# A change to a kernel

A Trainium2 kernel in raw Bass. Each change is traced through the code before it is run; then its result is given, and at the end why.

## The kernel

This version passes the check below. Parts that the changes do not touch are left out, as marked.

~~~python
from contextlib import ExitStack
import concourse.bass as bass
from concourse import mybir
ALU = mybir.AluOpType
ACT = mybir.ActivationFunctionType
AX = mybir.AxisListType
F32 = mybir.dt.float32
F16 = mybir.dt.float16
BF16 = mybir.dt.bfloat16
I32 = mybir.dt.int32
P = 128
STEPS = 12
DT = 6.0 / STEPS
# ... lines 14 to 17 left out
CHAINS = 16
BIG = 2.0 ** 16
CH = 512
ds = bass.ds
def wait(eng, sem, value):
    if not (isinstance(value, int) and value <= 0):
        eng.wait_ge(sem, value)
class Chain:
    def __init__(self, eng, sem, base=0):
        self.eng, self.sem, self.base, self.n = eng, sem, base, 0
    def __call__(self, ins):
# ... lines 29 to 34 stand in the diff
    HID = W1.shape[1]
    KT = -(-N // P)
    LASTK = N - (KT - 1) * P
    NF = N // CH
    TAIL = N - NF * CH
    TPC = CH // P
    ROUNDS = -(-E // (P * CHAINS))
    EC = ROUNDS * CHAINS
# ... lines 43 to 45 left out
    B = KT * J
    BS = B + B % 2
    SLOTS = B * CAP
    SETS = CHAINS // 4
    NCH = NF + 1
    PW = KT * 2 * D
# ... lines 52 to 57 stand in the diff
            return dram[NF * CH:N, :]
        return dram[ds(j * CH, CH), :].rearrange("(a p) d -> p a d", p=P)
    with ExitStack() as ctx:
        def sb(name, shape, dt=F32):
            return ctx.enter_context(nc.sbuf_tensor(name, shape, dt))
        def sem(name):
            return ctx.enter_context(nc.semaphore(name))
        adj = sb("adj", [P, KT * N + KT * N % 2], F16)
        parts = sb("parts", [P, 2 * PW], F16)
        state = sb("state", [P, KT * P])
# ... lines 68 to 83 stand in the diff
        decay = sb("decay", [P, 2])
        bound = sb("bound", [P, STEPS + 1])
# ... lines 86 to 93 stand in the diff
            def carve(n, view=None):
                words = n if dt == F32 else n + n % 2
                start, at[0] = at[0], at[0] + words
                assert at[0] <= limit
# ... lines 98 to 103 left out
        psum = ctx.enter_context(nc.psum_tensor("psum", [P, 8, CH], F32))
        ps = [psum[:, i, :] for i in range(8)]
# ... lines 106 to 110 left out
        tri, eye, big, negbig = (carve_f16(P).bitcast(BF16) for _ in range(4))
# ... lines 112 to 118 left out
        x_all = adj[:, EC * BS:EC * BS + 2 * KT * D].bitcast(F32).rearrange("p (k d) -> p k d", k=KT)
# ... lines 120 to 123 left out
        ratio = src_w
        rank_by_chain = rank.rearrange("p (q r) -> p q r", r=ROUNDS)
        hidden_f16 = hidden[:, :, :].rearrange("p a n -> p (a n)").bitcast(F16)
        scratch_f16, diff_f16, agg_f16 = (v[:, :].bitcast(F16) for v in (scratch, diff, agg))
# ... lines 128 to 134 stand in the diff
        mid_oh = [hidden_f16[:, i * WJE:i * WJE + WJ] for i in range(4)] + [scratch_f16[:, i * WJE:i * WJE + WJ] for i in range(2)] + \
                 [diff_f16[:, 0:WJ]]
        src_oh = [agg_f16[:, i * P:(i + 1) * P] for i in range(RING7)]
        s_edges, s_w, s_fill, s_iota, s_id, s_const = (sem("s_edges"), sem("s_w"), sem("s_fill"), sem("s_iota"),
                                                       sem("s_id"), sem("s_const"))
        s_cd, s_w0t, s_codes = sem("s_cd"), sem("s_w0t"), sem("s_codes")
        s_tri, s_xall = sem("s_tri"), sem("s_xall")
        PROWS = E // EC
        with nc.Block() as block:
            @block.sync
            def _(sp):
                sp.wait_ge(s_fill, 2)
                for dram, tile in ((src, src_i), (dst, dst_i)):
                    sp.dma_start(tile[0:PROWS, :], dram[0:PROWS * EC].rearrange("(p c) -> p c", c=EC)).then_inc(s_edges, 16)
                sp.dma_start(x_all[:, 0:KT - 1, :], x[0:(KT - 1) * P, :].rearrange("(k p) d -> p k d", p=P))\
                    .then_inc(s_xall, 16)
                sp.wait_ge(s_fill, 3)
# ... lines 152 to 159 stand in the diff
                    sp.dma_start(b2_col[:, :], b2.rearrange("(p a) -> p a", a=1)).then_inc(s_w, 16)
                    sp.dma_start(b_in_col[:, :], b_in.rearrange("(p a) -> p a", a=1)).then_inc(s_w, 16)
                    sp.dma_start(decay[:, 0:1], clearance.rearrange("(a n) -> a n", a=1).broadcast_to([P, 1])).then_inc(s_w, 16)
            @block.gpsimd
            def _(pool):
                pool.memset(src_i, -P * (KT + 1)).then_inc(s_fill, 1)
                pool.memset(dst_i, 0).then_inc(s_fill, 1)
                pool.memset(x_all[:, KT - 1, :], 0.0).then_inc(s_fill, 1)
# ... lines 168 to 176 left out
                pool.affine_select(out=tri, in_=tri, compare_op=ALU.is_ge, fill=0.0, base=-1,
                                   pattern=[[1, P]], channel_multiplier=-1).then_inc(s_tri, 1)
            @block.vector
# ... lines 180 to 186 stand in the diff
                link(nc.vector.tensor_scalar(mid, rank, -(J - 1) / 2.0, 1.0 / J, ALU.add, ALU.mult))
                link(nc.vector.tensor_scalar(mid, mid, 1.5 * 2.0 ** 23, -1.5 * 2.0 ** 23, ALU.add, ALU.add))
                link(nc.vector.scalar_tensor_tensor(rank, mid, -float(J), rank, ALU.mult, ALU.add))
                link(nc.vector.tensor_scalar(mid, mid, 1.0, None, ALU.add))
                link(nc.vector.tensor_scalar(code_i, src_i, P - 1, None, ALU.bitwise_and))
# ... lines 192 to 195 left out
                dve.wait_ge(s_w, 9 * 16)
# ... lines 197 to 211 left out
            def _(pe):
                pe.wait_ge(s_w, 9 * 16)
                pe.wait_ge(s_const, 1)
                nc.tensor.transpose(ps[0][:, 0:D], agg[:, 0:D], ident[:, :]).then_inc(s_w0t, 1)
        s_boh, s_cnt, s_cntc, s_half, s_halfc, s_base, s_round, s_read = (
            sem("s_boh"), sem("s_cnt"), sem("s_cntc"), sem("s_half"), sem("s_halfc"), sem("s_base"), sem("s_round"),
            sem("s_read"))
        s_pos, s_flag, s_flagc = sem("s_pos"), sem("s_flag"), sem("s_flagc")
        pair_of = [psum[:, i, 0:2 * B].rearrange("p (q b) -> p q b", q=2) for i in range(8)]
# ... lines 221 to 227 stand in the diff
                    with dve.Fori(start, stop) as g:
                        for u in range(UNROLL):
# ... lines 230 to 235 stand in the diff
                newton(nc.vector.reciprocal(ln_inv, ln_root))
                newton(nc.vector.tensor_tensor(ln_tmp, ln_var, ln_inv, ALU.mult))
                newton(nc.vector.tensor_tensor(ln_tmp, ln_root, ln_tmp, ALU.add))
# ... lines 239 to 244 stand in the diff
                        rank_by_chain[:, 4 * s:4 * s + 4, ds(r, 1)].rearrange("p q o -> p (q o)"),
                        psum[:, 2 * s:2 * s + 2, 0:2 * B].rearrange("p i (q b) -> p i q b", q=2),
                        AX.X, ALU.max).then_inc(s_read, 1)
# ... lines 248 to 273 left out
            def _(pe):
                for i in range(CHAINS // 2):
                    for r in range(ROUNDS):
                        pe.wait_ge(s_boh, (2 * i + 1) * ROUNDS + r + 1)
                        last = nc.tensor.matmul(pair_of[i], eye, bucket_oh[:, 2 * i:2 * i + 2, r, 0:B],
# ... lines 279 to 281 left out
                for h in range(2):
                    for q in range(CHAINS // 2):
                        last = nc.tensor.matmul(ps[h][:, 0:B], eye, chain_n[:, h * (CHAINS // 2) + q, :],
# ... lines 285 to 295 left out
                def mark(s, r):
                    for i in (2 * s, 2 * s + 1):
                        last = nc.tensor.matmul(pair_of[i], big, chain_tiles(i, r), start=False, stop=True,
                                                skip_group_check=True)
                    last.then_inc(s_round, 1)
# ... lines 301 to 312 left out
                pe.wait_ge(s_read, SETS * ROUNDS)
                nc.tensor.matmul(ps[7][:, 0:1], all_ones, flag_bf16, start=True, stop=True).then_inc(s_flag, 1)
            @block.scalar
# ... lines 316 to 323 stand in the diff
                act.wait_ge(s_ln0, KT + 1)
                for k in range(KT):
# ... lines 326 to 333 stand in the diff
                act.wait_ge(s_ln0, 3 * KT + 2)
                nc.scalar.activation(ln_root, ln_var, ACT.Sqrt).then_inc(s_root0, 1)
                act.wait_ge(s_inv0, 1)
                for k in range(KT):
                    nc.scalar.activation(x_all[:, k, :], x_all[:, k, :], ACT.Relu, scale=ln_inv[:, k:k + 1])\
                        .then_inc(s_ln0, 1)
                act.wait_ge(s_ln0, 4 * KT + 2)
                nc.scalar.activation(ln_parts[:, :, 0, :], x_all, ACT.Copy).then_inc(s_hi0, 1)
                for i in range(CHAINS // 2):
                    act.wait_ge(s_cnt, i + 1)
                    nc.scalar.activation(chain_n[:, 2 * i:2 * i + 2, :], pair_of[i], ACT.Copy).then_inc(s_cntc, 1)
                for h in range(2):
                    act.wait_ge(s_half, h + 1)
                    nc.scalar.activation(half_n[:, h, :], ps[h][:, 0:B], ACT.Copy).then_inc(s_halfc, 1)
            @block.gpsimd
            def _(pool):
                pool.wait_ge(s_hi0, 1)
                nc.gpsimd.tensor_tensor(ln_parts[:, :, 1, :], x_all, ln_parts[:, :, 0, :], ALU.subtract)
        s_soh, s_sused, s_slow, s_smid = sem("s_soh"), sem("s_sused"), sem("s_slow"), sem("s_smid")
        CUT = [(0, SLOTS // 2), (SLOTS // 2, SLOTS)]
        with nc.Block() as block:
            @block.vector
            def _(dve):
                with dve.Fori(0, EC // RING) as g:
                    for u in range(RING):
                        dve.wait_ge(s_sused, g * RING + u + 1)
                        c = g * RING + u
                        nc.vector.tensor_scalar(row_low[u], iota_row, rank[:, ds(c, 1)], low[:, ds(c, 1)],
                                                ALU.is_equal, ALU.mult).then_inc(s_slow, 1)
                        nc.vector.tensor_scalar(slot_oh[u], iota_slot, code[:, ds(c, 1)], None, ALU.is_equal)\
                            .then_inc(s_soh, 1)
                dve.wait_ge(s_sused, RING + EC)
                for h in range(2):
                    for i, (a, b) in enumerate(CUT):
                        nc.vector.tensor_copy(table[:, h, a:b], ps[2 * h + i][:, 0:b - a])
            @block.tensor
            def _(pe):
                pe.sem_inc(s_sused, RING)
                def products(g, first=False, final=False):
                    for u in range(RING):
                        pe.wait_ge(s_soh, g * RING + u + 1)
                        for h, rows in ((0, row_low), (1, row_mid)):
                            if h == 1:
                                pe.wait_ge(s_smid, g * RING + u + 1)
                            for i, (a, b) in enumerate(CUT):
                                last = nc.tensor.matmul(ps[2 * h + i][:, 0:b - a], rows[u], slot_oh[u][:, a:b],
# ... lines 380 to 386 left out
            def _(act):
                with act.Fori(0, EC // RING) as g:
                    for u in range(RING):
                        act.wait_ge(s_slow, g * RING + u + 1)
                        nc.scalar.activation(row_mid[u], row_low[u], ACT.Copy, scale=ratio[:, ds(g * RING + u, 1)])\
                            .then_inc(s_smid, 1)
# ... lines 393 to 396 left out
            def _(dve):
                with dve.Fori(0, KT) as k:
                    for i in range(TPK):
                        dve.wait_ge(s_mused, k * TPK + i + 1)
                        nc.vector.tensor_scalar(mid_oh[i % J], iota_mid1, table[:, 1, ds(k * TPK + i, 1)], None,
                                                ALU.is_equal)
                        nc.vector.tensor_scalar(src_oh[i % J], iota_src1, table[:, 0, ds(k * TPK + i, 1)], None,
                                                ALU.is_equal).then_inc(s_moh, 1)
            @block.tensor
            def _(pe):
                pe.sem_inc(s_mused, J)
                with pe.Fori(0, KT) as k:
                    for i in range(TPK):
                        j = i // CAP
                        if i % CAP == 0:
                            pe.wait_ge(s_bankfree, k * J + j + 1)
                        pe.wait_ge(s_moh, k * TPK + i + 1)
                        ins = nc.tensor.matmul(ps[j][:, 0:WJ], src_oh[i % J], mid_oh[i % J],
                                               start=(i % CAP == 0), stop=(i % CAP == CAP - 1))
                        ins.then_inc(s_mused, 1)
            @block.scalar
            def _(act):
                act.sem_inc(s_bankfree, J)
                with act.Fori(0, KT) as k:
                    for j in range(J):
                        act.wait_ge(s_mused, k * TPK + (j + 1) * CAP + J)
                        wj = (N - j + J - 1) // J
                        nc.scalar.activation(adj[:, ds(k * N + j, wj, J)], ps[j][:, 0:wj], ACT.Copy)\
                            .then_inc(s_bankfree, 1)
# ... lines 426 to 439 left out
            def _(sp):
                with overflowed(sp):
                    sp.dma_start(ln_dram[:, :], parts[:, PW:2 * PW]).then_inc(g_saved, 16)
                    sp.wait_ge(g_fill, 2)
                    for dram, tile in ((src, src_g), (dst, dst_g)):
                        sp.dma_start(tile[0:PROWS, :], dram[0:PROWS * EC].rearrange("(p c) -> p c", c=EC))\
                            .then_inc(g_edges, 16)
                    sp.wait_ge(s_evac, 1 + KT)
                    sp.wait_ge(g_saved, 16)
                    sp.dma_start(parts[:, PW:2 * PW], ln_dram[:, :]).then_inc(g_back, 16)
                    sp.wait_ge(g_back, 16)
            @block.gpsimd
            def _(pool):
                with overflowed(pool):
                    pool.memset(src_g, -1).then_inc(g_fill, 1)
                    pool.memset(dst_g, 0).then_inc(g_fill, 1)
                    pool.wait_ge(g_saved, 16)
                    pool.iota(iota_dst, [[1, N]], base=-(N // 2), channel_multiplier=0,
                              allow_small_or_imprecise_dtypes=True).then_inc(g_iota, 1)
                    pool.iota(iota_g, [[1, P]], base=0, channel_multiplier=0,
                              allow_small_or_imprecise_dtypes=True).then_inc(g_iota, 1)
# ... lines 461 to 506 left out
        def width(j):
            return TAIL if isinstance(j, int) and j == NF else CH
# ... lines 509 to 526 left out
        def parity(t):
            if isinstance(t, int):
                return t % 2
            assert t.out_of_modulus % 2 == 0
            return t.guaranteed_mod_val % 2
        def part(t, k, h):
            return ds(parity(t) * PW + k * 2 * D + h * D, D)
        def parts4(t, j, h, a, p):
            v = parts[0:p, ds(parity(t) * PW + j * TPC * 2 * D, a * 2 * D)].rearrange("p (a h d) -> p a h d", a=a, h=2)
            return v[:, :, h, :]
        def tiled(t, a, p):
            return t[0:p, 0:a * D].rearrange("p (a d) -> p a d", a=a)
# ... lines 539 to 541 left out
        def aggregate(eng, bank, t, j, wait_parts=None, between=None):
            w = width(j)
            for k in range(KT):
                if wait_parts is not None:
                    wait_parts(k)
                for h in range(2):
                    last = nc.tensor.matmul(bank[:, 0:w], parts[:, part(t, k, h)], adj[:, ds(j * CH + k * N, w)],
# ... lines 549 to 558 left out
        s_ones = sem("s_ones")
        s_x1, s_ln, s_lnt, s_lntc, s_in, s_st, s_stt, s_hi, s_lo = (
            sem("s_x1"), sem("s_ln"), sem("s_lnt"), sem("s_lntc"), sem("s_in"), sem("s_st"), sem("s_stt"),
            sem("s_hi"), sem("s_lo"))
        x1_buf = diff
        lnt_buf = rdeg
        with nc.Block() as block:
            @block.sync
            def _(sp):
                for j in range(NCH):
                    a, p = (1, TAIL) if j == NF else (TPC, P)
                    wait(sp, s_x1, j)
                    sp.dma_start(tiled(x_buf, a, p) if j < NF else x_buf[0:p, 0:D], node_rows(x, j)).then_inc(s_xin1, 16)
                    sp.wait_ge(s_x1, j + 1)
                    sp.dma_start(node_rows(x1_dram, j), tiled(x1_buf, a, p) if j < NF else x1_buf[0:p, 0:D])\
                        .then_inc(s_x1out, 16)
                    if j < NF:
                        sp.wait_ge(s_rdeg, j + 1)
                        sp.dma_start(rdeg_dram[j], rdeg_buf).then_inc(s_rdegout, 16)
# ... lines 578 to 584 stand in the diff
            def _(pe):
                def degrees(j):
                    w = width(j)
                    if j == 0:
# ... lines 589 to 595 stand in the diff
                def product(j):
                    a, p = (1, TAIL) if j == NF else (TPC, P)
                    pe.wait_ge(s_sum, j + 1)
                    wait(pe, s_x1, j)
                    for i in range(a):
                        last = nc.tensor.matmul(ps[2][0:p, i * D:(i + 1) * D], agg[:, i * P:i * P + p], w0t[:, :],
                                                start=True, stop=True)
                    last.then_inc(s_y, 1)
                def normed_to_features(j):
# ... lines 605 to 607 left out
                    for i in range(a):
                        last = nc.tensor.transpose(ps[3][:, i * P:i * P + p], xc_buf[0:p, i * D:(i + 1) * D],
                                                   ident[0:p, 0:p])
                    last.then_inc(s_lnt, 1)
# ... lines 612 to 616 left out
                def state_to_nodes(j):
# ... lines 618 to 622 left out
                    for i in range(a):
                        last = nc.tensor.transpose(ps[5][:, i * D:(i + 1) * D],
# ... lines 625 to 646 left out
            def _(act):
# ... lines 648 to 651 left out
                def second_input(j):
# ... lines 653 to 663 left out
                    nc.scalar.activation(parts4(0, j, 0, a, p), tiled(ps[5], a, p), ACT.Copy,
                                         scale=scale[0:p, 0:1]).then_inc(s_hi, 1)
# ... lines 666 to 671 left out
            def _(dve):
# ... lines 673 to 695 left out
                def low_halves(j):
                    a, p = (1, TAIL) if j == NF else (TPC, P)
                    dve.wait_ge(s_hi, j + 1)
                    nc.vector.scalar_tensor_tensor(parts4(0, j, 1, a, p), tiled(ps[5], a, p), scale[0:p, 0:1],
                                                   parts4(0, j, 0, a, p), ALU.mult, ALU.subtract).then_inc(s_lo, 1)
                def reciprocal_degrees(j):
# ... lines 702 to 709 left out
                    nc.vector.reciprocal(out_t[:, 0:w], out_t[:, 0:w]).then_inc(s_rdeg, 1)
                sums(0)
                for j in range(NCH):
                    normed(j)
                    reciprocal_degrees(j)
                    if j >= 1:
                        low_halves(j - 1)
# ... lines 717 to 741 stand in the diff
                            sp.wait_ge(t_aggs, t * NCH - 1)
                        sp.dma_start(rdeg[:, :], rdeg_dram[j]).then_inc(t_rdeg, 16)
                step(0)
                with sp.Fori(1, STEPS) as t:
# ... lines 746 to 752 stand in the diff
                        sp.wait_ge(t_fin, j)
                    sp.dma_start(tiled(scratch, a, p) if j < NF else scratch[0:p, 0:D], node_rows(x1_dram, j)).then_inc(t_x1, 16)
# ... lines 755 to 760 stand in the diff
                    n = t * NCH + j
                    if not (isinstance(n, int) and n < 2):
                        wait(pe, t_aggs, n - 1)
                    aggregate(pe, agg_bank(j), t, j, wait_parts, between).then_inc(t_agg, 1)
# ... lines 765 to 807 stand in the diff
                    def wait_parts(k):
                        if k == 0:
                            wait(pe, t_parts, t * NCH + NF - 1)
                        if k == (NF - 1) * TPC:
                            wait(pe, t_parts, t * NCH + NF)
# ... lines 813 to 831 stand in the diff
                with pe.Fori(0, (LAST - 1) // 2) as pair:
                    for t in (pair * 2 + 1, pair * 2 + 2):
# ... lines 834 to 925 stand in the diff
    import numpy as _np
    import concourse.bacc as _bacc
    from concourse import mybir as _mybir
# ... lines 929 to 940 left out
~~~

## The check

Each version is built for the chip and then run in the instruction-level simulator with its race detector on. The run must end, and the outputs must be finite and agree with the reference within bounds. A version can fail by a data race, a semaphore race, a deadlock, NaN or inf, wrong values, a read of memory that it has not written, or a refusal by the build. The simulator fills memory that was never written with NaN and refuses most reads of bytes that still belong to an earlier tile.

## Change 1, to the kernel above

~~~diff
--- before.py
+++ after.py
@@ -29,6 +29,10 @@
         ins.then_inc(self.sem, 1)
         self.n += 1
         self.eng.wait_ge(self.sem, self.base + self.n)
+class Buffers:
+    def __init__(self, agg, agg_half, hid, hid_half, diff, state_half, hid_banks):
+        self.agg, self.agg_half, self.hid, self.hid_half = agg, agg_half, hid, hid_half
+        self.diff, self.state_half, self.hid_banks = diff, state_half, hid_banks
 def graph_layers_kernel(nc, x, src, dst, W0, b0, W_in, b_in, W1, b1, W2, b2, clearance, out):
     N, D = x.shape
     E = src.shape[0]
@@ -52,6 +56,7 @@
     assert E % EC == 0 and D == P and HID == 2 * D and NF * TPC == KT - 1 and TAIL == LASTK
     rdeg_dram = nc.dram_tensor("rdeg_scratch", [NCH, P, CH], F32, kind="Internal").ap()
     ln_dram = nc.dram_tensor("ln_scratch", [P, PW], F16, kind="Internal").ap()
+    w_max_dram = nc.dram_tensor("w_max_scratch", [P * 3], F32, kind="Internal").ap()
     x1_dram = nc.dram_tensor("x1_scratch", [N, D], F32, kind="Internal").ap()
     def node_rows(dram, j):
         if isinstance(j, int) and j == NF:
@@ -68,16 +73,16 @@
         rdeg = sb("rdeg", [P, CH])
         rdeg_tail = sb("rdeg_tail", [P, TAIL])
         agg = sb("agg", [P, CH])
-        agg_tail = sb("agg_tail", [P, TAIL])
         hidden = sb("hidden", [P, 2, CH])
         scratch = sb("scratch", [P, CH])
         diff = sb("diff", [P, CH])
-        w1 = sb("w1", [P, HID])
-        w2 = sb("w2", [P, 2, D])
-        w_in = sb("w_in", [P, D])
-        w0t = sb("w0t", [P, D])
-        b0_row = sb("b0_row", [P, D])
+        w1_half = [sb(f"w1_half{h}", [P, HID], F16) for h in range(2)]
+        w2_half = [sb(f"w2_half{h}", [P, 2, D], F16) for h in range(2)]
+        room = sb("room", [P, 4 * P])
+        w_in, w0t, b0_row = (room[:, i * D:(i + 1) * D] for i in range(3))
+        ones = room[:, 3 * D:3 * D + P // 2].bitcast(F16)
         ident = sb("ident", [P, P])
+        ident_f16 = sb("ident_f16", [P, P], F16)
         b1_col = sb("b1_col", [P, 2])
         b2_col = sb("b2_col", [P, 1])
         b_in_col = sb("b_in_col", [P, 1])
@@ -86,8 +91,12 @@
         scale = sb("scale", [P, STEPS + 1])
         unscale = sb("unscale", [P, STEPS + 1])
         step_scale = sb("step_scale", [P, 2])
+        gelu_scale = sb("gelu_scale", [P, STEPS])
+        w_max = sb("w_max", [P, 9])
+        mlp_unscale = sb("mlp_unscale", [P, 3])
+        mlp_scale = sb("mlp_scale", [P, 3])
+        out_unscale = sb("out_unscale", [P, 1])
         stat = sb("stat", [P, 8, TPC])
-        ones = sb("ones", [P, P], F16)
         overflow = sb("overflow", [P, 1], I32)
         def carver(region, dt, limit):
             at = [0]
@@ -128,7 +137,10 @@
         RING = 4
         SLE = SLOTS + SLOTS % 2
         slot_oh = [hidden_f16[:, i * SLE:i * SLE + SLOTS] for i in range(3)] + [scratch_f16[:, 0:SLOTS]]
-        ln_squares = hidden[:, :, :].rearrange("p a (b d) -> p (a b) d", d=D)
+        ln_squares = hidden[:, 0, :].rearrange("p (b d) -> p b d", d=D)
+        w1_f32 = hidden[:, 1, 0:HID]
+        w2_f32 = hidden[:, 1, HID:2 * HID].rearrange("p (h d) -> p h d", h=2)
+        w_max_all = scratch[:, 0:P * 3]
         row_low = [agg_f16[:, i * P:(i + 1) * P] for i in range(RING)]
         row_mid = [agg_f16[:, (RING + i) * P:(RING + i + 1) * P] for i in range(RING)]
         RING7 = J
@@ -152,8 +164,8 @@
                 sp.dma_start(x_all[0:LASTK, KT - 1, :], x[(KT - 1) * P:N, :]).then_inc(s_xall, 16)
                 sp.dma_start(agg[:, 0:D], W0).then_inc(s_w, 16)
                 sp.dma_start(w_in[:, :], W_in).then_inc(s_w, 16)
-                sp.dma_start(w1[:, :], W1).then_inc(s_w, 16)
-                sp.dma_start(w2[:, :, :], W2.rearrange("(h p) n -> p h n", p=P)).then_inc(s_w, 16)
+                sp.dma_start(w1_f32, W1).then_inc(s_w, 16)
+                sp.dma_start(w2_f32, W2.rearrange("(h p) n -> p h n", p=P)).then_inc(s_w, 16)
                 sp.dma_start(b0_row[:, :], b0.rearrange("(a n) -> a n", a=1).broadcast_to([P, D])).then_inc(s_w, 16)
                 with nc.allow_non_contiguous_dma("bias columns"):
                     sp.dma_start(b1_col[:, :], b1.rearrange("(h p) -> p h", p=P)).then_inc(s_w, 16)
@@ -180,7 +192,7 @@
             def _(dve):
                 link = Chain(dve, s_cd)
                 dve.wait_ge(s_const, 1)
-                for tile, factor in ((eye, 1.0), (big, BIG), (negbig, -BIG)):
+                for tile, factor in ((ident_f16[:, :], 1.0), (eye, 1.0), (big, BIG), (negbig, -BIG)):
                     nc.vector.tensor_scalar(tile, ident[:, :], factor, None, ALU.mult)
                 dve.wait_ge(s_edges, 32)
                 link(nc.vector.tensor_copy(rank, dst_i))
@@ -221,7 +233,16 @@
         s_ln0, s_root0, s_inv0, s_cn, s_hi0 = (sem("s_ln0"), sem("s_root0"), sem("s_inv0"), sem("s_cn"), sem("s_hi0"))
         ln_parts = parts[:, PW:2 * PW].rearrange("p (k h d) -> p k h d", k=KT, h=2)
         UNROLL = 5
+        s_wm, s_wmout, s_wmall = sem("s_wm"), sem("s_wmout"), sem("s_wmall")
         with nc.Block() as block:
+            @block.sync
+            def _(sp):
+                sp.wait_ge(s_wm, 7)
+                with nc.allow_non_contiguous_dma("three words a partition"):
+                    sp.dma_start(w_max_dram.rearrange("(p c) -> p c", c=3), w_max[:, 6:9]).then_inc(s_wmout, 16)
+                sp.wait_ge(s_wmout, 16)
+                sp.dma_start(w_max_all, w_max_dram.rearrange("(a n) -> a n", a=1).broadcast_to([P, 3 * P]))\
+                    .then_inc(s_wmall, 16)
             @block.vector
             def _(dve):
                 def one_hots(start, stop):
@@ -230,6 +251,12 @@
                             nc.vector.tensor_scalar(adj_bf16[:, ds(g * (UNROLL * BS) + u * BS, B)], iota_b,
                                                     code[:, ds(g * UNROLL + u, 1)], None, ALU.is_equal)\
                                 .then_inc(s_boh, 1)
+                small = Chain(dve, s_wm)
+                for i, w in enumerate((w1_f32, b1_col[:, :], hidden[:, 1, HID:2 * HID])):
+                    small(nc.vector.tensor_reduce(w_max[:, i:i + 1], w, AX.X, ALU.max))
+                    small(nc.vector.tensor_reduce(w_max[:, 3 + i:4 + i], w, AX.X, ALU.min))
+                small(nc.vector.scalar_tensor_tensor(w_max[:, 6:9], w_max[:, 3:6], -1.0, w_max[:, 0:3],
+                                                     ALU.mult, ALU.max))
                 one_hots(0, EC // UNROLL // 2)
                 newton = Chain(dve, s_cn)
                 dve.wait_ge(s_root0, 1)
@@ -239,6 +266,22 @@
                 newton(nc.vector.tensor_scalar(ln_tmp, ln_tmp, 0.5 / LN_SCALE, None, ALU.mult))
                 nc.vector.reciprocal(ln_inv, ln_tmp).then_inc(s_inv0, 1)
                 one_hots(EC // UNROLL // 2, EC // UNROLL)
+                dve.wait_ge(s_wmall, 16)
+                small(nc.vector.tensor_reduce(w_max[:, 0:3], w_max_all.rearrange("p (q c) -> p c q", c=3), AX.X, ALU.max))
+                small(nc.vector.tensor_reduce(w_max[:, 3:4], bound[:, :], AX.X, ALU.max))
+                small(nc.vector.tensor_scalar(w_max[:, 4:5], w_max[:, 3:4], w_max[:, 0:1], float(D), ALU.mult, ALU.mult))
+                small(nc.vector.tensor_tensor(w_max[:, 1:2], w_max[:, 1:2], w_max[:, 4:5], ALU.add))
+                small(nc.vector.tensor_scalar(w_max[:, 0:3], w_max[:, 0:3], 2.0 ** -40, None, ALU.max))
+                small(nc.vector.tensor_scalar(mlp_unscale[:, :].bitcast(I32), w_max[:, 0:3].bitcast(I32), 0x7F800000,
+                                              None, ALU.bitwise_and))
+                small(nc.vector.tensor_scalar(mlp_unscale[:, :], mlp_unscale[:, :], 2.0 ** -14, None, ALU.mult))
+                small(nc.vector.reciprocal(mlp_scale[:, :], mlp_unscale[:, :]))
+                small(nc.vector.tensor_scalar(gelu_scale[:, :], unscale[:, 0:STEPS], mlp_unscale[:, 0:1], None, ALU.mult))
+                small(nc.vector.tensor_tensor(out_unscale[:, :], mlp_unscale[:, 1:2], mlp_unscale[:, 2:3], ALU.mult))
+                for w, half, c in ((w1_f32, [v[:, :] for v in w1_half], 0), (w2_f32, [v[:, :, :] for v in w2_half], 2)):
+                    small(nc.vector.tensor_scalar(half[0], w, mlp_scale[:, c:c + 1], None, ALU.mult))
+                    small(nc.vector.scalar_tensor_tensor(half[1], w, mlp_scale[:, c:c + 1], half[0],
+                                                         ALU.mult, ALU.subtract))
                 def read(r, s):
                     dve.wait_ge(s_round, SETS * r + s + 1)
                     nc.vector.tensor_reduce(
@@ -316,8 +359,8 @@
             def _(act):
                 act.wait_ge(s_xall, 32)
                 for k in range(KT):
-                    wait(act, s_ln0, k - 7)
-                    nc.scalar.activation(ln_squares[:, k % 8, :], x_all[:, k, :], ACT.Copy,
+                    wait(act, s_ln0, k - TPC + 1)
+                    nc.scalar.activation(ln_squares[:, k % TPC, :], x_all[:, k, :], ACT.Copy,
                                          accum_out=ln_sum[:, k:k + 1]).then_inc(s_ln0, 1)
                 act.wait_ge(s_ln0, KT)
                 nc.scalar.activation(ln_neg_mean, ln_sum, ACT.Copy, scale=-1.0 / D).then_inc(s_ln0, 1)
@@ -326,8 +369,8 @@
                     nc.scalar.activation(x_all[:, k, :], x_all[:, k, :], ACT.Identity,
                                          bias=ln_neg_mean[:, k:k + 1]).then_inc(s_ln0, 1)
                 for k in range(KT):
-                    act.wait_ge(s_ln0, KT + 2 + k + (KT - 8 if k >= 8 else 0))
-                    nc.scalar.activation(ln_squares[:, k % 8, :], x_all[:, k, :], ACT.Square,
+                    act.wait_ge(s_ln0, KT + 2 + k + (KT - TPC if k >= TPC else 0))
+                    nc.scalar.activation(ln_squares[:, k % TPC, :], x_all[:, k, :], ACT.Square,
                                          accum_out=ln_sq[:, k:k + 1]).then_inc(s_ln0, 1)
                 act.wait_ge(s_ln0, 3 * KT + 1)
                 nc.scalar.activation(ln_var, ln_sq, ACT.Copy, scale=1.0 / D, bias=EPS).then_inc(s_ln0, 1)
@@ -578,7 +621,7 @@
                 sp.wait_ge(s_x1out, 16 * NCH)
             @block.gpsimd
             def _(pool):
-                pool.memset(ones[:, :], 1.0).then_inc(s_ones, 1)
+                pool.memset(ones, 1.0).then_inc(s_ones, 1)
                 pool.memset(parts[:, (KT - 1) * 2 * D:KT * 2 * D], 0.0).then_inc(s_pad, 1)
                 pool.memset(state[:, N:KT * P], 0.0).then_inc(s_pad, 1)
             @block.tensor
@@ -589,7 +632,7 @@
                         pe.wait_ge(s_ones, 1)
                     wait(pe, s_degmax, j - 1)
                     for k in range(KT):
-                        last = nc.tensor.matmul(ps[6 + j % 2][:, 0:w], ones[:, :],
+                        last = nc.tensor.matmul(ps[6 + j % 2][:, 0:w], ones,
                                                 adj[:, k * N + j * CH:k * N + j * CH + w],
                                                 start=(k == 0), stop=(k == KT - 1))
                     last.then_inc(s_deg, 1)
@@ -717,25 +760,49 @@
                     if j < NF:
                         sums(j + 1)
                 low_halves(NF)
-        (t_parts, t_agg, t_aggs, t_hid, t_gelu, t_out, t_tanh, t_state, t_tr, t_hi, t_rdeg, t_cs,
-         t_x1, t_fin, t_store, t_scale) = (
-            sem("t_parts"), sem("t_agg"), sem("t_aggs"), sem("t_hid"), sem("t_gelu"),
-            sem("t_out"), sem("t_tanh"), sem("t_state"), sem("t_tr"), sem("t_hi"), sem("t_rdeg"), sem("t_cs"),
-            sem("t_x1"), sem("t_fin"), sem("t_store"), sem("t_scale"))
-        HIDB, OUTB, TRB = (ps[3], ps[4]), ps[5], ps[6]
+        (t_agg, t_aggs, t_ahi, t_alo, t_hid, t_gelu, t_hhi, t_hlo, t_out, t_tanh, t_cs, t_state, t_shi, t_slo, t_tr,
+         t_parts, t_rdeg, t_x1, t_fin, t_store, t_scale, t_pad) = (
+            sem("t_agg"), sem("t_aggs"), sem("t_ahi"), sem("t_alo"), sem("t_hid"), sem("t_gelu"), sem("t_hhi"),
+            sem("t_hlo"), sem("t_out"), sem("t_tanh"), sem("t_cs"), sem("t_state"), sem("t_shi"), sem("t_slo"),
+            sem("t_tr"), sem("t_parts"), sem("t_rdeg"), sem("t_x1"), sem("t_fin"), sem("t_store"), sem("t_scale"),
+            sem("t_pad"))
+        OUTB, TRB = ps[5], ps[6]
         LAST = STEPS - 1
+        hidden_lo = hidden[:, 1, :].bitcast(F16)
+        state_f16 = hidden[:, 0, :].bitcast(F16)
+        TE = TAIL + TAIL % 2
+        small_f16 = room[:, 4 * TAIL:4 * P].bitcast(F16)
+        full = Buffers(
+            agg=agg[:, :],
+            agg_half=[scratch_f16[:, h * CH:(h + 1) * CH] for h in range(2)],
+            hid=[hidden[:, 0, :], diff[:, :]],
+            hid_half=[[agg_f16[:, i * CH:(i + 1) * CH], hidden_lo[:, i * CH:(i + 1) * CH]] for i in range(2)],
+            diff=diff[:, :],
+            state_half=[state_f16[:, h * CH:(h + 1) * CH] for h in range(2)],
+            hid_banks=[ps[3], ps[4]])
+        tail = Buffers(
+            agg=room[:, 0:TAIL],
+            agg_half=[small_f16[:, i * TE:i * TE + TAIL] for i in range(2)],
+            hid=[room[:, i * TAIL:(i + 1) * TAIL] for i in (1, 2)],
+            hid_half=[[small_f16[:, (2 + 2 * i + h) * TE:(2 + 2 * i + h) * TE + TAIL] for h in range(2)]
+                      for i in range(2)],
+            diff=room[:, 3 * TAIL:4 * TAIL],
+            state_half=[small_f16[:, 6 * TE + h * P:6 * TE + (h + 1) * P] for h in range(2)],
+            hid_banks=[ps[7][:, 0:TAIL], ps[7][:, P:P + TAIL]])
+        def bufs(j):
+            return tail if j == NF else full
         def agg_bank(j):
-            return ps[2] if isinstance(j, int) and j == NF else ps[j % 2]
+            return ps[2] if j == NF else ps[j % 2]
         def shape_of(j):
             return (1, TAIL) if j == NF else (TPC, P)
         def state_cols(j, i=0, n=None):
             return state[:, ds(j * CH + i * P, width(j) if n is None else n)]
+        HALVES = ((0, 0), (1, 0), (0, 1))
         with nc.Block() as block:
             @block.sync
             def _(sp):
                 def step(t):
                     for j in range(NF):
-                        m = t * NF + j
                         if j >= 1:
                             sp.wait_ge(t_aggs, t * NCH + j)
                         elif not isinstance(t, int):
@@ -746,7 +813,6 @@
                     step(t)
                 for j in range(NCH):
                     a, p = shape_of(j)
-                    n = LAST * NCH + j
                     if j == 0:
                         sp.wait_ge(t_gelu, 2 * STEPS * NCH)
                     else:
@@ -755,6 +821,10 @@
                     sp.wait_ge(t_fin, j + 1)
                     sp.dma_start(node_rows(out, j), tiled(rdeg, a, p) if j < NF else rdeg[0:p, 0:D]).then_inc(t_store, 16)
                 sp.wait_ge(t_store, 16 * NCH)
+            @block.gpsimd
+            def _(pool):
+                for h in range(2):
+                    pool.memset(tail.state_half[h], 0.0).then_inc(t_pad, 1)
             @block.tensor
             def _(pe):
                 def chunk_sum(t, j, wait_parts=None, between=None):
@@ -765,43 +835,54 @@
                 def project_up(t, j):
                     n = t * NCH + j
                     w = width(j)
-                    wait(pe, t_aggs, n + 1)
-                    src_t = agg_tail if j == NF else agg
+                    wait(pe, t_alo, n + 1)
+                    wait(pe, t_gelu, 2 * (n - NF) if j == NF else 2 * n)
                     for half in range(2):
-                        wait(pe, t_gelu, 2 * n)
-                        nc.tensor.matmul(HIDB[half][:, 0:w], w1[:, half * P:(half + 1) * P], src_t[:, 0:w],
-                                         start=True, stop=True).then_inc(t_hid, 1)
+                        for i, (hw, ha) in enumerate(HALVES):
+                            last = nc.tensor.matmul(bufs(j).hid_banks[half][:, 0:w],
+                                                    w1_half[hw][:, half * P:(half + 1) * P],
+                                                    bufs(j).agg_half[ha][:, 0:w], start=(i == 0), stop=(i == 2))
+                        last.then_inc(t_hid, 1)
                 def project_down(t, j):
                     n = t * NCH + j
                     w = width(j)
                     wait(pe, t_tanh, n)
                     for half in range(2):
-                        wait(pe, t_gelu, 2 * n + 1 + half)
-                        last = nc.tensor.matmul(OUTB[:, 0:w], w2[:, half, :], hidden[:, half, 0:w],
-                                                start=(half == 0), stop=(half == 1))
+                        wait(pe, t_hlo, 2 * n + 1 + half)
+                        for i, (hw, ha) in enumerate(HALVES):
+                            last = nc.tensor.matmul(OUTB[:, 0:w], w2_half[hw][:, half, :],
+                                                    bufs(j).hid_half[half][ha][:, 0:w],
+                                                    start=(half == 0 and i == 0), stop=(half == 1 and i == 2))
                     last.then_inc(t_out, 1)
-                def to_nodes(t, j, final=False):
+                def to_nodes(t, j):
                     n = t * NCH + j
-                    a, p = shape_of(j)
+                    wait(pe, t_slo, n + 1)
+                    if j == NF and isinstance(t, int):
+                        pe.wait_ge(t_pad, 2)
+                    wait(pe, t_parts, n)
+                    for i in range(shape_of(j)[0]):
+                        for h in range(2):
+                            last = nc.tensor.transpose(TRB.bitcast(F16)[:, (2 * i + h) * D:(2 * i + h + 1) * D],
+                                                       bufs(j).state_half[h][:, i * P:(i + 1) * P], ident_f16[:, :])
+                    last.then_inc(t_tr, 1)
+                def to_nodes_last(j):
+                    n = LAST * NCH + j
                     wait(pe, t_state, n + 1)
-                    if final:
-                        if j >= 1:
-                            wait(pe, t_fin, j)
-                        else:
-                            wait(pe, t_parts, LAST * NCH)
+                    if j >= 1:
+                        wait(pe, t_fin, j)
                     else:
-                        wait(pe, t_parts, n)
-                    for i in range(a):
+                        wait(pe, t_parts, LAST * NCH)
+                    for i in range(shape_of(j)[0]):
                         last = nc.tensor.transpose(TRB[:, i * D:(i + 1) * D], state_cols(j, i, P), ident[:, :])
                     last.then_inc(t_tr, 1)
                 def middle(t, final=False):
                     for j in range(1, NCH):
                         def between(k, j=j):
-                            if k == 3:
+                            if k == MID[0]:
                                 project_up(t, j - 1)
-                            if k == 11:
+                            if k == MID[1]:
                                 project_down(t, j - 1)
-                            if k == 19 and not final:
+                            if k == MID[2] and not final:
                                 to_nodes(t, j - 1)
                         chunk_sum(t, j, between=between if j < NF else None)
                 def bridge(t):
@@ -813,19 +894,13 @@
                         if k == NF * TPC:
                             wait(pe, t_parts, (t + 1) * NCH)
                     def between(k):
-                        if k == 1:
-                            project_up(t, NF - 1)
-                        if k == 6:
-                            project_down(t, NF - 1)
-                        if k == 7:
-                            project_up(t, NF)
-                        if k == 10:
-                            to_nodes(t, NF - 1)
-                        if k == 15:
-                            project_down(t, NF)
-                        if k == 19:
-                            to_nodes(t, NF)
+                        for at, part_of, j in zip(BRIDGE, (project_up, project_up, project_down, project_down,
+                                                           to_nodes, to_nodes), (NF - 1, NF) * 3):
+                            if k == at:
+                                part_of(t, j)
                     chunk_sum(t + 1, 0, wait_parts, between)
+                MID = (5, 12, 21)
+                BRIDGE = (0, 3, 8, 12, 16, 19)
                 chunk_sum(0, 0)
                 middle(0)
                 bridge(0)
@@ -834,92 +909,129 @@
                         middle(t)
                         bridge(t)
                 middle(LAST, True)
-                for j in (NF - 1, NF):
-                    project_up(LAST, j)
-                    project_down(LAST, j)
+                for part_of in (project_up, project_down):
+                    for j in (NF - 1, NF):
+                        part_of(LAST, j)
                 for j in range(NCH):
-                    to_nodes(LAST, j, True)
+                    to_nodes_last(j)
             @block.scalar
             def _(act):
-                def dense(t, j, final=False):
+                def gelu(t, j):
                     n = t * NCH + j
                     w = width(j)
+                    if j < NF:
+                        wait(act, t_tr, n)
+                        wait(act, t_state, n)
                     for half in range(2):
-                        wait(act, t_hid, 2 * n + 1 + half)
-                        wait(act, t_out, n)
-                        nc.scalar.activation(hidden[:, half, 0:w], HIDB[half][:, 0:w], ACT.Gelu,
-                                             bias=b1_col[:, half:half + 1]).then_inc(t_gelu, 1)
+                        wait(act, t_hid, 2 * n + 2 if j == NF else 2 * n + 1 + half)
+                        nc.scalar.activation(bufs(j).hid[half][:, 0:w], bufs(j).hid_banks[half][:, 0:w], ACT.Gelu,
+                                             bias=b1_col[:, half:half + 1], scale=step_scale[:, 0:1]).then_inc(t_gelu, 1)
+                def tanh(t, j):
+                    n = t * NCH + j
+                    w = width(j)
                     wait(act, t_out, n + 1)
-                    wait(act, t_state, n)
-                    nc.scalar.activation(diff[:, 0:w], OUTB[:, 0:w], ACT.Tanh, bias=b2_col[:, :]).then_inc(t_tanh, 1)
-                    if not final:
-                        a, p = shape_of(j)
-                        wait(act, t_tr, n + 1)
-                        nc.scalar.activation(parts4(t + 1, j, 0, a, p), tiled(TRB, a, p), ACT.Copy,
-                                             scale=step_scale[0:p, 1:2]).then_inc(t_hi, 1)
-                for j in range(NCH):
-                    dense(0, j)
+                    nc.scalar.activation(bufs(j).diff[:, 0:w], OUTB[:, 0:w], ACT.Tanh, bias=b2_col[:, :],
+                                         scale=out_unscale[:, :]).then_inc(t_tanh, 1)
+                def split_nodes(t, j):
+                    n = t * NCH + j
+                    a, p = shape_of(j)
+                    wait(act, t_tr, n + 1)
+                    nc.scalar.activation(parts[0:p, ds(parity(t + 1) * PW + j * TPC * 2 * D, a * 2 * D)],
+                                         TRB.bitcast(F16)[0:p, 0:a * 2 * D], ACT.Copy).then_inc(t_parts, 1)
+                def step(t, final=False):
+                    for j in range(NF - 1):
+                        gelu(t, j)
+                        tanh(t, j)
+                        if not final:
+                            split_nodes(t, j)
+                    for part_of in (gelu, tanh, split_nodes)[:2 if final else 3]:
+                        for j in (NF - 1, NF):
+                            part_of(t, j)
+                step(0)
                 with act.Fori(0, (LAST - 1) // 2) as pair:
-                    for t in (pair * 2 + 1, pair * 2 + 2):
-                        for j in range(NCH):
-                            dense(t, j)
-                for j in range(NCH):
-                    dense(LAST, j, True)
+                    step(pair * 2 + 1)
+                    step(pair * 2 + 2)
+                step(LAST, True)
             @block.vector
             def _(dve):
-                def scale_out(t, j):
+                def mean(t, j):
                     n = t * NCH + j
                     w = width(j)
+                    b = bufs(j)
+                    r = rdeg_tail if j == NF else rdeg
                     wait(dve, t_agg, n + 1)
                     if j < NF:
                         wait(dve, t_rdeg, 16 * (t * NF + j + 1))
-                    wait(dve, t_hid, 2 * (n - NF) if j == NF else 2 * n)
-                    dst_t, r = (agg_tail, rdeg_tail) if j == NF else (agg, rdeg)
-                    nc.vector.scalar_tensor_tensor(dst_t[:, 0:w], agg_bank(j)[:, 0:w], step_scale[:, 0:1], r[:, 0:w],
-                                                   ALU.mult, ALU.mult).then_inc(t_aggs, 1)
-                def dense(t, j, final):
+                    wait(dve, t_out, n - NF if j == NF else n)
+                    nc.vector.tensor_tensor(b.agg[:, 0:w], agg_bank(j)[:, 0:w], r[:, 0:w], ALU.mult).then_inc(t_aggs, 1)
+                    wait(dve, t_aggs, n + 1)
+                    nc.vector.tensor_copy(b.agg_half[0][:, 0:w], b.agg[:, 0:w]).then_inc(t_ahi, 1)
+                    wait(dve, t_ahi, n + 1)
+                    nc.vector.tensor_tensor(b.agg_half[1][:, 0:w], b.agg[:, 0:w], b.agg_half[0][:, 0:w],
+                                            ALU.subtract).then_inc(t_alo, 1)
+                def split_hidden(t, j):
                     n = t * NCH + j
                     w = width(j)
+                    b = bufs(j)
+                    for half in range(2):
+                        wait(dve, t_gelu, 2 * n + 1 + half)
+                        nc.vector.tensor_scalar(b.hid_half[half][0][:, 0:w], b.hid[half][:, 0:w], mlp_scale[:, 1:2],
+                                                None, ALU.mult).then_inc(t_hhi, 1)
+                        wait(dve, t_hhi, 2 * n + 1 + half)
+                        nc.vector.scalar_tensor_tensor(b.hid_half[half][1][:, 0:w], b.hid[half][:, 0:w],
+                                                       mlp_scale[:, 1:2], b.hid_half[half][0][:, 0:w],
+                                                       ALU.mult, ALU.subtract).then_inc(t_hlo, 1)
+                def update(t, j, final):
+                    n = t * NCH + j
+                    w = width(j)
+                    b = bufs(j)
                     wait(dve, t_tanh, n + 1)
-                    nc.vector.scalar_tensor_tensor(diff[:, 0:w], state_cols(j), decay[:, 1:2], diff[:, 0:w],
+                    nc.vector.scalar_tensor_tensor(b.diff[:, 0:w], state_cols(j), decay[:, 1:2], b.diff[:, 0:w],
                                                    ALU.mult, ALU.add).then_inc(t_cs, 1)
                     wait(dve, t_cs, n + 1)
-                    nc.vector.scalar_tensor_tensor(state_cols(j), diff[:, 0:w], DT, state_cols(j),
+                    nc.vector.scalar_tensor_tensor(state_cols(j), b.diff[:, 0:w], DT, state_cols(j),
                                                    ALU.mult, ALU.add).then_inc(t_state, 1)
+                    if not final:
+                        wait(dve, t_state, n + 1)
+                        if j == NF and isinstance(t, int):
+                            dve.wait_ge(t_pad, 2)
+                        nc.vector.tensor_scalar(b.state_half[0][:, 0:w], state_cols(j), step_scale[:, 1:2], None,
+                                                ALU.mult).then_inc(t_shi, 1)
+                        wait(dve, t_shi, n + 1)
+                        nc.vector.scalar_tensor_tensor(b.state_half[1][:, 0:w], state_cols(j), step_scale[:, 1:2],
+                                                       b.state_half[0][:, 0:w], ALU.mult, ALU.subtract)\
+                            .then_inc(t_slo, 1)
+                def finish(j):
                     a, p = shape_of(j)
-                    if not final:
-                        wait(dve, t_hi, n + 1)
-                        nc.vector.scalar_tensor_tensor(parts4(t + 1, j, 1, a, p), tiled(TRB, a, p),
-                                                       step_scale[0:p, 1:2], parts4(t + 1, j, 0, a, p),
-                                                       ALU.mult, ALU.subtract).then_inc(t_parts, 1)
-                def finish(t, j):
-                    a, p = shape_of(j)
-                    wait(dve, t_tr, t * NCH + j + 1)
+                    wait(dve, t_tr, LAST * NCH + j + 1)
                     wait(dve, t_x1, 16 * (j + 1))
                     if j >= 1:
                         wait(dve, t_store, 16 * j)
                     nc.vector.tensor_tensor(tiled(rdeg, a, p), tiled(scratch, a, p), tiled(TRB, a, p), ALU.add)\
                         .then_inc(t_fin, 1)
                 def step(t, final=False):
-                    wait(dve, t_aggs, t * NCH)
-                    wait(dve, t_parts, t * NCH)
-                    nc.vector.tensor_copy(step_scale[:, 0:1], unscale[:, ds(t, 1)])
+                    wait(dve, t_gelu, t * 2 * NCH)
+                    wait(dve, t_slo, t * NCH)
+                    nc.vector.tensor_copy(step_scale[:, 0:1], gelu_scale[:, ds(t, 1)])
                     nc.vector.tensor_copy(step_scale[:, 1:2], scale[:, ds(t + 1, 1)]).then_inc(t_scale, 1)
                     wait(dve, t_scale, t + 1)
-                    scale_out(t, 0)
+                    mean(t, 0)
                     for j in range(1, NF):
-                        dense(t, j - 1, final)
-                        scale_out(t, j)
-                    scale_out(t, NF)
-                    dense(t, NF - 1, final)
-                    dense(t, NF, final)
+                        split_hidden(t, j - 1)
+                        update(t, j - 1, final)
+                        mean(t, j)
+                    mean(t, NF)
+                    for j in (NF - 1, NF):
+                        split_hidden(t, j)
+                    for j in (NF - 1, NF):
+                        update(t, j, final)
                 step(0)
                 with dve.Fori(0, (LAST - 1) // 2) as pair:
                     step(pair * 2 + 1)
                     step(pair * 2 + 2)
                 step(LAST, True)
                 for j in range(NCH):
-                    finish(LAST, j)
+                    finish(j)
 _INS = ['x', 'src', 'dst', 'L0_gnn_W', 'L0_gnn_b', 'L1_gnn_W_in', 'L1_gnn_b_in', 'L1_gnn_W1', 'L1_gnn_b1', 'L1_gnn_W2',
         'L1_gnn_b2', 'L1_gnn_clearance']
 def kernel(**inputs):
~~~

### Trace

1. The diff, hunk by hunk.
   - A `Buffers` class and `w_max_dram`.
   - SBUF: `agg_tail`, `w1`, `w2`, `w_in`, `w0t`, `b0_row` and `ones` go. `w1_half`, `w2_half`, `room` (holding `w_in`, `w0t`, `b0_row`, `ones`), `ident_f16` and small scale tiles come.
   - `ln_squares` shrinks to `hidden[:, 0, :]`. `w1_f32` and `w2_f32` sit in `hidden[:, 1, :]`, `w_max_all` in `scratch`.
   - The weight DMAs get new targets, and `ident_f16` joins the cast loop.
   - A weight-maximum round trip through DRAM: `s_wm`, `s_wmout`, `s_wmall`, with sync and vector code.
   - Layer-norm waits use TPC instead of 8.
   - `ones` is now an AP.
   - The step block: new semaphores, `full`/`tail` buffers, tail hidden banks in `ps[7]`, f16 split products on PE, f16 transposes, new ACT and DVE step bodies, a pool block for `t_pad`, and new `MID`/`BRIDGE` points.

2. Space. Bytes per partition removed: w1 1024, w2 1024, three of 512, ones 256, agg_tail 4*TAIL; that is 3840 + 4*TAIL. Added: w1_half 1024, w2_half 1024, room 2048, ident_f16 256, plus about 120 of small tiles; about 4472. Growth is under 640 bytes. N is not printed, so no total is formed.

3. Tail carving. Does `small_f16` hold its six TE slices and two P slices? It has 2*(512 - 4*TAIL) f16 elements and needs 6*TE + 256, so TAIL must be at most about 54. TAIL is not printed; left open.

4. Weight maxima. Three trips of `small` give six increments and the `scalar_tensor_tensor` the seventh, which agrees with `sp.wait_ge(s_wm, 7)`. Sync then stores, waits 16, and reloads with a broadcast. The vector queue waits `s_wmall` 16 before reducing `w_max_all`. The weights' DMAs are covered by `dve.wait_ge(s_w, 9 * 16)` in the earlier block. Later `small` links each wait for their own count. `bound` and `unscale` are written in left-out lines, so that part rests on them.

5. Layer-norm squares. `ln_squares` has CH/D = 4 slots. First loop: k = 4 waits `s_ln0` 1, which is slot 0's earlier write. Second loop: k waits KT + 2 + k + KT - 4, which is the completion of square k - 4 on a base of 2*KT + 1. With k = 4 that is 2*KT + 2. Closed. Slots stay in `hidden[:, 0, :]`, clear of the weights.

6. PSUM operands. `TRB.bitcast(F16)` takes 8 transposes of 128 f16 = 1024 elements, one 2 KiB bank. The Trainium skill's PSUM page says transposes write the input dtype, in aligned pairs for unit step and even runs; 128 columns are even and each start is a multiple of 256 bytes. ScalarE may read any dtype from PSUM. Closed.

7. Padding. `tail.state_half` is memset over P columns by Pool. DVE waits `t_pad` 2 before writing TAIL columns at t = 0, and PE waits it too before the transposes. Closed.

8. Full-chunk aliasing. `hid[0]` and `state_half` both lie in `hidden[:, 0, :]`; `hid[1]` and `diff` are one tile; `hid_half[0]` lies over `agg`.
   - GELU overwriting `state_half` is held by `wait(act, t_tr, n)`, and overwriting `diff` by `wait(act, t_state, n)`.
   - `mean` overwriting `agg` and `scratch` is held by `wait(dve, t_out, n)`, since the product down follows the product up.
   - The overwrite of `agg` by `hid_half[0]` follows `t_gelu`, which follows `t_hid`, which follows `t_alo`.
   The memory is ordered. Each wait must also be reachable in every step.

9. Count of `t_tr` in a non-final step. `middle(t)` passes `between` only for j = 1 .. NF-1, so `to_nodes(t, 0 .. NF-2)` runs at `MID[2]`. `bridge(t)` runs `to_nodes` for NF-1 and NF. Each call increments once, giving NCH per step, provided KT exceeds 21. Step 0, first full chunks: `gelu(0, 0)` waits 0, and `gelu(0, 1)` waits 1, met by `to_nodes(0, 0)` in the sum of chunk 1. A middle step, t = 5, j = 2: the wait is 5*NCH + 2, met by `to_nodes(5, 1)`. Closed for these trips.

10. Does the last step also supply `t_tr`? STEPS = 12, so LAST = 11. The loop has (11 - 1)//2 = 5 trips, t = 1 .. 10. Bridges run for t = 0 .. 10, so `t_tr` totals 11*NCH when step 11 begins its chunks. `middle(LAST, True)` has `if k == MID[2] and not final:`, so it issues no transpose. The only other increments are in `to_nodes_last`, after `middle(LAST, True)` and after the final products up and down.

11. ACT in that step: `step(LAST, True)` calls `gelu(t, j)` without a final flag. For j = 0 the wait is 11*NCH, met. For j = 1 (below NF) it is
    `wait(act, t_tr, n)` with n = 11*NCH + 1.
    The semaphore stands at 11*NCH, so ACT stops, in front of both `t_gelu` increments for that chunk.

12. Can PE get to `to_nodes_last` meanwhile? The sum of chunk 2 calls `project_down(LAST, 1)`, which waits `t_hlo` 2*(11*NCH + 1) + 1. That increment comes from `split_hidden(11, 1)` on DVE, which waits `t_gelu` 2*(11*NCH + 1) + 1, which ACT has not issued. PE is therefore held before `to_nodes_last`, and DVE is held too. The cycle is ACT on `t_tr`, PE on `t_hlo`, DVE on `t_gelu`. The removed ACT code waited on `t_tr` only under `if not final:`, so this cycle is new.

13. Remaining places. `tail` GELU skips the `t_tr` wait through `if j < NF`, which does not help chunks 1 .. NF-1. In the bridge, KT = 21 would put `to_nodes` for NF-1 at k = 16, level with its own parts wait, and `MID[2]` past the loop; that would also hang, but KT is not printed. `project_up`, with tail banks in `ps[7]`, waits 2*(n - NF) = 2*t*NCH on `t_gelu`, the previous step's last GELU. Closed.

14. Weighing. No printed line gives an earlier certain fault: the aliases are ordered, the f16 transposes are legal, and the weight chain counts agree. The wait of step 11 is unmeetable on every schedule once the final step reaches chunk 1. The forecast is a hang in step t = 11, with ACT waiting for a transpose that the final step does not issue until after the work ACT owes.

Verdict before the run: it deadlocks (chance of passing: 3 in 100).

### Result

The version deadlocked.

~~~text
DeadlockException: Deadlock detected!
simulate(): machine quiescent with 46 timeline(s) still parked — deadlock:
  core 0 I-3575: parked on SemWait { wait: SyncWait { sync_type: semaphore, id: 172, ant_name: Some("t_aggs"), wait_mode: sem_ge_reg, wait_value: None, wait_reg: Some("SP_tmp_3572") }, receive_overhead_ns: 0 }
  core 0 I-5538: parked on SemWait { wait: SyncWait { sync_type: semaphore, id: 178, ant_name: Some("t_hlo"), wait_mode: sem_ge_imm, wait_value: Some(157), wait_reg: None }, receive_overhead_ns: 29 }
~~~

## Trying a fix

Steps 10 to 12 found it. Of 46 parked timelines the message shows two: `t_hlo` 157 is `project_down`'s 2*78 + 1, so n = 78 = 11*NCH + 1 with NCH = 7; the `t_aggs` wait has its value in a register. ACT needs `t_tr` 78; step 11 begins at 77.

~~~diff
--- before.py
+++ after.py
@@ -921,5 +921,5 @@
                     w = width(j)
                     if j < NF:
-                        wait(act, t_tr, n)
+                        wait(act, t_tr, min(n, LAST * NCH) if isinstance(t, int) else n)
                         wait(act, t_state, n)
                     for half in range(2):
~~~

In step 11 every full-chunk GELU now waits for `t_tr` 77, which the bridges supply. That covers the last reads of `state_half`, since the final update writes none; `t_state` still guards `diff`. Step 0 and the loop keep their counts. The new risk is the tail of the program, never reached before: `to_nodes_last`, `finish` and the reload of `scratch`. Their waits agree as printed, but a race or wrong values there remain possible. Chance of passing: 87 in 100.

The patched version passed the check.

The pass confirms that step 11 completes and that `to_nodes_last`, `finish` and the reload of `scratch` hold in the simulator; the patched version was not run on a chip. The forecast's "which the bridges supply" is inexact: each `bridge` gives two increments, and `middle` gives the other five of a step. The patch cures the fault. It gives up no part of the change, and the check asks for no other repair.

## Why change 1 failed

The rule comes from the code: a wait needs an increment that can run before it. Before the change GELU needed no such wait. `state_half` did not exist, the transposes read `state` itself, and `wait(act, t_out, n)` kept `hidden` until the product down had read it.

The cap is a cure because the last step writes no `state_half`, so no half in it waits to be transposed, and `wait(act, t_state, n)` still protects `diff`.

A chip would hang too: by the code no increment can arrive, and the Trainium skill's page on hangs names unsatisfiable semaphore waits as a cause. Not run there.

The trace in hindsight. Steps 10 to 12 decided it, and they hold. NCH = 7 gives NF = 6 and, with TPC = 4, KT = 25, so step 9's proviso that KT exceeds 21 holds, and step 13's hang at KT = 21 is in neither the failing nor the patched version. Step 8 is wrong on one alias: only the high halves, `hid_half[i][0]`, lie over `agg`, while the low halves, `hid_half[i][1]`, lie in `hidden[:, 1, :]`. Their reuse is ordered too, since `mean` of the chunk waits `t_out` n before `split_hidden` writes them. Step 3's bound on TAIL rested on an unprinted value; the pass of the patched version makes an overrun there unlikely. Step 4 rested on left-out writers of `bound` and `unscale`, as it said; the pass shows no unwritten read there.

To carry over. When a change adds a buffer-reuse wait to a step shared with a final step, count the increments that the final step really issues before that wait, chunk by chunk. Where `not final` skips a producer, a wait that counts on one of the skipped increments must be capped, skipped or met by another increment that can run first; a cap must still cover the last reads of the buffer.
